# A change to a kernel

A Trainium2 kernel in raw Bass. Each change is traced through the code before it is run; then its result is given, and at the end why.

## The inputs

From the reference program:

~~~python
kernel_name = 'mk_conv_attn_hybrid_d2_conv_nhwc512_r4_eaf68a'
~~~

The reference program's inputs, by name, type and shape:

~~~text
x: float32 [16, 16, 16, 128]
L0_conv_w_qkv: float32 [1536, 128]
L0_conv_pos_embedding: float32 [15, 15]
L0_conv_w_out: float32 [128, 512]
L0_conv_b_out: float32 [128]
L1_attn_w_qkv: float32 [128, 384]
L1_attn_b_qkv: float32 [384]
L1_attn_w_out: float32 [128, 128]
L1_attn_b_out: float32 [128]
L1_ffn_router_w: float32 [8, 128]
L1_ffn_router_b: float32 [8]
L1_ffn_fc1_w: float32 [8, 512, 128]
L1_ffn_fc1_b: float32 [8, 512]
L1_ffn_fc2_w: float32 [8, 128, 256]
L1_ffn_fc2_b: float32 [8, 128]
~~~

## The kernel

This version passes the check below. Parts that the changes do not touch are left out, as marked.

~~~python
import numpy as np
import concourse.bass as bass
from concourse import mybir
from contextlib import ExitStack
B, C = 16, 128
TOK = 256
NTOK = B * TOK
H0, D0 = 16, 32
NCH = H0 * D0 // 128
WIN = 64
NWIN = TOK // WIN
H1, D1 = 8, 16
PAD1 = 32
QK1 = 2 * C
W1COLS = 2 * QK1 + H1 * PAD1
E, HID, TOPK = 8, 256, 2
NFC = E * HID // 128
TS = 256
NS = TS // 128
REGION = NTOK
NULL_ROW = E * REGION
NT = (TOPK * NTOK - E) // TS + E
ROW = C + 2
WT = 4 * 128 + 2 * C + 5
STG = 4
XB = 6
YB = 3
GRP = 512
NGRP = NTOK // GRP
MAXT = NTOK // TS
PBUFS = 4
AU, BU = 4, 8
GU = 10
QUAD = 4
PTBUFS = 6
GATHER_AWAKE = 32
SCALE0 = D0 ** -0.5
SCALE1 = C ** -0.5
EPS = 1e-5
C0_DMAS, C1_DMAS, F_DMAS = (2 + NCH) * 16, 8 * 16, 16
GN_FIRST = B // 4
class Image:
    def __init__(self, j, half, par):
        self.j, self.half, self.par = j, half, par
    def cols(self, width):
        return slice(self.j * width, (self.j + 1) * width)
def wait(eng, sem, value):
    if value <= 0:
        return
    eng.wait_ge(sem, value)
def chunk_use(n):
    return n + n // NCH
def value_use(pr):
    return (NCH + 1) * pr + NCH
def steps_back(J, prev, n, back):
    k = n - back
    if k >= 0:
        return [] if J is None else [(J, k)]
    return [] if prev is None else [(prev, k + BU)]
def four_heads(J, prev, n):
    return [(x, k - QUAD + 1) for x, k in steps_back(J, prev, n, 3)] if n % QUAD == 2 else []
def turned(J, prev, n):
    if n % 2:
        return []
    u = n // 2 - 1
    return [(x, u % AU) for x in ((J if u >= 0 else prev),) if x is not None]
def applied(J, prev, n):
    return turned(J, prev, n - 1) if n % 2 else []
def collected(J, prev, n):
    if n % 2:
        return []
    return applied(J, prev, n - 1) if n else ([] if prev is None else [(prev, 2)])
def values_made(G, A, n):
    if n % NCH:
        return []
    return [(x, (n // NCH - 1) % 2) for x in ((G if n else A),) if x is not None]
def hybrid_kernel(nc, x_tok, x_ch, w0, wo0, bo0, pos, mask, ident_d, gmat_d, sel_d, iota_d,
                  w1, bq1, bk1, bv1, wo1, bo1, rw, rb, f1, f1b, f2, f2b, out):
    f32, f32r, u32 = mybir.dt.float32, mybir.dt.float32r, mybir.dt.uint32
    ALU, ACT, AX = mybir.AluOpType, mybir.ActivationFunctionType, mybir.AxisListType
    ctx = ExitStack()
    with ctx:
        def sb(name, shape, dt=f32):
            return ctx.enter_context(nc.sbuf_tensor(name, shape, dt))
        def sem(name):
            return ctx.enter_context(nc.semaphore(name))
        def sem2(name):
            return [sem(f"{name}{p}") for p in range(2)]
        ident = sb("ident", [128, 128])
        t2f = sb("t2f", [C, TOK])
# ... lines 91 to 93 left out
        bias0 = sb("bias0", [128, 2, 8, 8])
        half = sb("half", [128, B])
        wo0s = sb("wo0s", [128, NCH, C])
        bo0s = sb("bo0s", [128, 2, C])
# ... lines 98 to 118 left out
        tn2 = sb("tn2", [128, 2, 2, C])
        rec = sb("rec", [128, 2, 2, 2, ROW])
        lg = sb("lg", [128, 2, E])
        mx8 = sb("mx8", [128, 2, 8])
# ... lines 123 to 131 left out
        slotf = sb("slotf", [128, 2, 2])
        slot = sb("slot", [128, 2, 2, 2], u32)
        o1 = sb("o1", [128, 2, TOK])
        t1b = sb("t1b", [128, 2, 2, C])
        t2 = sb("t2", [128, 2, C])
        st2, mv2, rs2 = sb("st2", [128, 2, 6]), sb("mv2", [128, 2, 2]), sb("rs2", [128, 2])
        with ExitStack() as first:
            def sf(name, shape):
                return first.enter_context(nc.sbuf_tensor(name, shape, f32))
# ... lines 141 to 148 left out
        def sa_(name, shape, dt=f32):
            return attention.enter_context(nc.sbuf_tensor(name, shape, dt))
# ... lines 151 to 215 left out
        slots = nc.dram_tensor("slots", (NULL_ROW + TS, ROW), f32).ap()
        ysl = nc.dram_tensor("ysl", (TOPK * NTOK + NT * TS, C), f32).ap()
        def bank(name):
            return ctx.enter_context(nc.psum_tensor(name, [128, 512], f32))
        pG, pM, pSA, pSB, pTA, pTB, pOA, pOB = (bank(n) for n in ("pG", "pM", "pSA", "pSB", "pTA", "pTB", "pOA", "pOB"))
        d_x = [sem(f"d_x{n}") for n in range(4)]
        d_c0 = sem("d_c0")
        d_c1 = sem("d_c1")
        d_gm, d_w0, d_wv = sem("d_gm"), sem("d_w0"), sem("d_wv")
        d_mask = sem("d_mask")
        d_pos = sem("d_pos")
        d_fw, d_f = sem("d_fw"), sem("d_f")
        z_half, z_kv, z_k1 = sem("z_half"), sem2("z_kv"), sem("z_k1")
        c_w0h, c_w0l, c_wvh, c_wvl, c_w1s, c_w1h, c_w1l, c_bq, c_bias = (
            sem(n) for n in ("c_w0h", "c_w0l", "c_wvh", "c_wvl", "c_w1s", "c_w1h", "c_w1l", "c_bq", "c_bias"))
        gn_st, gn_ag, gn_sq, gn_e2, gn_mm, gn_cp, gn_q, gn_v, gn_eps, gn_pow = (
            sem(n) for n in ("gn_st", "gn_ag", "gn_sq", "gn_e2", "gn_mm", "gn_cp", "gn_q", "gn_v", "gn_eps", "gn_pow"))
        x_c, x_s, x_h, x_l = sem("x_c"), sem("x_s"), sem("x_h"), sem("x_l")
        g_mm, g_ev = sem("g_mm"), sem("g_ev")
        sa_mm, sa_add, sa_max, sa_sub, sa_exp, sa_sum, sa_rcp, sa_nrm = (
            sem(n) for n in ("sa_mm", "sa_add", "sa_max", "sa_sub", "sa_exp", "sa_sum", "sa_rcp", "sa_nrm"))
        ta_mm, ta_ev, oa_mm, oa_ev = (sem(n) for n in ("ta_mm", "ta_ev", "oa_mm", "oa_ev"))
        sb_mm, sb_max, sb_exp, sb_rcp, sb_nrm = (sem(n) for n in ("sb_mm", "sb_max", "sb_exp", "sb_rcp", "sb_nrm"))
        tb_mm, tb_ev, ob_mm, ob_ev = (sem(n) for n in ("tb_mm", "tb_ev", "ob_mm", "ob_ev"))
        xt_dma = [sem("xt_dma0"), sem("xt_dma1")]
        k1_dma = [sem("k1_dma0"), sem("k1_dma1")]
        m_xb, m_o, m_t, m_st, m_ag, m_eps, m_pow, m_tn, m_T, m_hi, m_lo, m_k, m_khi, m_klo, m_q, m_qhi, m_qlo = (
            sem(n) for n in ("m_xb", "m_o", "m_t", "m_st", "m_ag", "m_eps", "m_pow", "m_tn", "m_T", "m_hi", "m_lo",
                             "m_k", "m_khi", "m_klo", "m_q", "m_qhi", "m_qlo"))
        m_v, m_vev, m_tb = (sem(n) for n in ("m_v", "m_vev", "m_tb"))
        r_o, r_t, r_st, r_ag, r_eps, r_pow, r_tn, r_T, r_f, r_lg, r_lgev, r_two = (
            sem(n) for n in ("r_o", "r_t", "r_st", "r_ag", "r_eps", "r_pow", "r_tn", "r_T", "r_f",
                             "r_lg", "r_lgev", "r_two"))
        res_dma = sem("res_dma")
        q_top, q_d, q_exp, q_both, q_den, q_fin, q_w2, q_a1, q_pos, q_place, q_slot, q_mine = (
            sem(n) for n in ("q_top", "q_d", "q_exp", "q_both", "q_den", "q_fin", "q_w2", "q_a1", "q_pos", "q_place",
                             "q_slot", "q_mine"))
        slot_dma = sem2("slot_dma")
        z_pool, z_later = sem("z_pool"), sem("z_later")
        z_slot = sem2("z_slot")
        t_tot, t_mm, t_cnt, t_drow, t_dexp, t_valid, t_chain = (
            sem(n) for n in ("t_tot", "t_mm", "t_cnt", "t_drow", "t_dexp", "t_valid", "t_chain"))
        x_dma = [sem(f"x_dma{n}") for n in range(XB)]
        y_dma = [sem(f"y_dma{n}") for n in range(YB)]
        y_in = [sem(f"y_in{n}") for n in range(NGRP // 2)]
        o_dma = sem("o_dma")
        e_w, e_x, e_xT, e_h1, e_h2, e_sil, e_gat, e_y, y_ev, y_T, y_w, e_dst, o_one, o_two = (
            sem(n) for n in ("e_w", "e_x", "e_xT", "e_h1", "e_h2", "e_sil", "e_gat", "e_y", "y_ev", "y_T", "y_w",
                             "e_dst", "o_one", "o_two"))
        zeros_d = sel_d.rearrange("p k -> (p k)")[64 * E * 128:64 * E * 128 + TOK * ROW]
        slots_v = slots[0:NULL_ROW, :].rearrange("(e b r) c -> e b (r c)", e=E, b=B)
        ysl_v = ysl[0:TOPK * NTOK, :].rearrange("(k g s p) c -> k g p s c", k=TOPK, g=NGRP, p=128)
        out_v = out.rearrange("(g s p) c -> g p s c", g=NGRP, p=128)
        xt_v = x_tok.rearrange("(b s p) c -> p b s c", s=2, p=128)
        pos_t = pos.tensor
        w0v = w0[:, 2 * H0 * D0:3 * H0 * D0]
        LAGS = (2, 1, 0, -1, -2, -3, -4, -5)
        def peeled(i):
            return [Image(i + lag, (i + lag) // 2, (i + lag) % 2) if 0 <= i + lag < B else None for lag in LAGS]
        def pipeline(iteration, after=None):
            for i in range(-2, B + 5):
                iteration(*peeled(i))
                if after is not None:
                    after(i)
        def draining(A, M, Bm):
            if A is None and M is not None and M.j == B - 1:
                return 0
            return 1 if M is None and Bm is not None else None
        def rows_landed(eng):
            for b in range(YB):
                eng.wait_ge(y_dma[b], 16 * NS * ((NT - 1 - b) // YB + 1))
        def projection(J, use):
            return pM if J.j < 2 and use % 2 else pG
        def projection_read(J, use):
            return J.j * GU + use - (1 if J.j < 2 else 0)
        GN_PARTS = (range(0, GN_FIRST), range(GN_FIRST, B))
        block = ctx.enter_context(nc.Block())
        @block.sync
        def _(sp):
            sp.dma_start(xch[:, 0:NTOK // 4], x_ch[:, 0:NTOK // 4]).then_inc(d_x[0], 16)
            sp.dma_start(xch[:, NTOK // 4:NTOK // 2], x_ch[:, NTOK // 4:NTOK // 2]).then_inc(d_x[1], 16)
            sp.dma_start(masks[:, :, :, :], mask.rearrange("p (r x y) -> p r x y", r=2, x=8)).then_inc(d_mask, 16)
            for qx in range(8):
                for r in range(2):
                    p = r * WIN + qx * 8
                    sp.dma_start(posr[p:p + 8, :, :],
                                bass.AP(tensor=pos_t, offset=(7 - qx) * 15, ap=[[1, 8], [15, 8], [1, 8]]))\
                     .then_inc(d_pos, 16)
            sp.dma_start(xch[:, NTOK // 2:3 * NTOK // 4], x_ch[:, NTOK // 2:3 * NTOK // 4]).then_inc(d_x[2], 16)
            sp.dma_start(xch[:, 3 * NTOK // 4:NTOK], x_ch[:, 3 * NTOK // 4:NTOK]).then_inc(d_x[3], 16)
            sp.dma_start(ident[:, :], ident_d).then_inc(d_c0, 16)
            for c in range(NCH):
                sp.dma_start(wo0s[c * D0:(c + 1) * D0, :, :],
                             wo0[c * 128:(c + 1) * 128, :].rearrange("(r d) o -> d r o", d=D0)).then_inc(d_c0, 16)
            sp.dma_start(bo0s[:, :, :], bo0.partition_broadcast(128)).then_inc(d_c0, 16)
            sp.dma_start(wo1s[:, :, :], wo1.rearrange("(g p) c -> p g c", p=128)).then_inc(d_c1, 16)
            sp.dma_start(bo1s[:, :, :], bo1.partition_broadcast(128)).then_inc(d_c1, 16)
            sp.dma_start(w1s, w1).then_inc(d_c1, 16)
            sp.dma_start(bq1s[:, :], bq1).then_inc(d_c1, 16)
            sp.dma_start(bk1s[:, :], bk1).then_inc(d_c1, 16)
            sp.dma_start(bv1s[:, :], bv1).then_inc(d_c1, 16)
            sp.dma_start(rws[:, :], rw).then_inc(d_c1, 16)
            sp.dma_start(rbs[:, :, :], rb.partition_broadcast(128)).then_inc(d_c1, 16)
            sp.dma_start(iota[:, :], iota_d).then_inc(d_f, 16)
            def iteration(X, G, A, M, Bm, R, L, K):
                if A is not None:
                    wait(sp, m_t, A.j - 1)
                if A is not None:
                    sp.dma_start(xt[:, A.par, :, :],
                                 xt_v[:, A.j:A.j + 1, :, :].rearrange("p b s c -> p (b s) c"))\
                      .then_inc(xt_dma[A.par], 16)
                if L is not None:
                    wait(sp, z_slot[L.par], L.half * 16)
                    sp.dma_start(slots_v[:, L.j:L.j + 1, :].rearrange("e b n -> e (b n)"),
                                 zeros_d.partition_broadcast(E)).then_inc(z_slot[L.par], 16)
                if R is not None:
                    sp.wait_ge(r_t, R.j + 1)
                    sp.dma_start(res2[:, R.cols(TOK)], t2[:, :, :].rearrange("p s c -> p (s c)")).then_inc(res_dma, 16)
                if M is not None:
                    wait(sp, m_klo, M.j + 1)
                    if M.j < 2:
                        sp.wait_ge(z_k1, M.j + 1)
                    for h in range(8):
                        rows = slice(D1 * h, D1 * h + D1)
                        sp.dma_start(kbd1[M.par][rows, :, :, h % 4, :].bitcast(f32), kst1[rows, :, :, :].bitcast(f32))\
                          .then_inc(k1_dma[M.par], 16)
            def after(i):
                if i == B:
                    sp.wait_ge(sa_mm, B * AU)
                    sp.wait_ge(oa_mm, B * AU)
                    sp.dma_start(fw[:, :, 0:4 * 128], f1.rearrange("p (e k) -> p e k", e=E)).then_inc(d_fw, 16)
                    sp.dma_start(fw[:, :, 4 * 128:4 * 128 + 2 * C], f2.rearrange("p (e k) -> p e k", e=E)).then_inc(d_fw, 16)
                    sp.dma_start(fw[:, :, WT - 5:WT - 1], f1b.rearrange("p (e k) -> p e k", e=E)).then_inc(d_fw, 16)
                    sp.dma_start(fw[:, :, WT - 1], f2b.rearrange("e c -> c e"), allow_slow_non_contiguous=True)\
                      .then_inc(d_fw, 16)
            pipeline(iteration, after)
            sp.wait_ge(z_slot[0], 16 * (B // 2))
            sp.dma_start(slots[NULL_ROW:NULL_ROW + TS, :].rearrange("(a r) c -> a (r c)", a=2),
                         zeros_d[0:TS * ROW // 2].partition_broadcast(2)).then_inc(z_slot[0], 16)
            sp.wait_ge(z_slot[0], 16 * (B // 2) + 16)
            sp.wait_ge(t_drow, 1)
            for p in range(2):
                sp.wait_ge(slot_dma[p], 4 * 16 * (B // 2))
            for t in range(NT):
                if t >= XB:
                    sp.wait_ge(y_w, t - XB + 1)
                row = sp.value_load(t_row[0:1, t:t + 1], min_val=0, max_val=NULL_ROW)
                sp.dma_start(xt2[:, t % XB, :, :], slots[bass.ds(row, TS), :].rearrange("(s p) c -> p s c", p=128))\
                  .then_inc(x_dma[t % XB], 16)
            rows_landed(sp)
            for g in range(NGRP):
                sp.dma_start(yc[:, 0, g, :].rearrange("p (s c) -> p s c", c=C), ysl_v[0, g]).then_inc(y_in[g // 2], 16)
            for g in range(NGRP):
                sp.wait_ge(o_two, g + 1)
                sp.dma_start(out_v[g], yc[:, 0, g, :].rearrange("p (s c) -> p s c", c=C)).then_inc(o_dma, 16)
            sp.wait_ge(o_dma, 16 * NGRP)
        @block.gpsimd
        def _(pool):
            pool.memset(half[:, :], -0.5).then_inc(z_half, 1)
            pool.wait_ge(z_half, 1)
            pool.memset(v0[:, 0, :, :, :, :, :], 0.0).then_inc(z_kv[0], 1)
            pool.memset(ones[:, :], 1.0).then_inc(z_pool, 1)
            def group_roots(part):
                t = slice(GN_PARTS[part].start, GN_PARTS[part].stop)
                pool.wait_ge(gn_eps, part + 1)
                pool.tensor_tensor(grs[:, t], gsq[:, t], half[:, t], ALU.pow).then_inc(gn_pow, 1)
                pool.wait_ge(gn_pow, part + 1)
            group_roots(0)
            def iteration(X, G, A, M, Bm, R, L, K):
                if X is not None and X.j == GN_FIRST:
                    group_roots(1)
                if X is not None and X.j == 1:
                    pool.memset(v0[:, 1, :, :, :, :, :], 0.0).then_inc(z_kv[1], 1)
                    pool.memset(ahead[:, :, :], 0.0)
                    pool.memset(both[:, :, :, :], 0.0).then_inc(z_pool, 1)
                    pool.iota(laterf[:, :], [[1, 128]], base=0, channel_multiplier=-1).then_inc(z_pool, 1)
                    pool.iota(tokid[:, :, :], [[128, 2 * B], [NTOK, 2]], base=0, channel_multiplier=1).then_inc(z_pool, 1)
                    pool.iota(ebase[:, :], [[REGION, E]], base=0, channel_multiplier=0,
                              allow_small_or_imprecise_dtypes=True).then_inc(z_pool, 1)
                    pool.iota(step_n[:, :], [[TS, MAXT]], base=0, channel_multiplier=0, allow_small_or_imprecise_dtypes=True)
                    pool.iota(tile_n[:, :], [[1, NT]], base=0, channel_multiplier=0, allow_small_or_imprecise_dtypes=True)
                    pool.iota(row_n[:, :], [[128, NS]], base=0, channel_multiplier=1, allow_small_or_imprecise_dtypes=True)
                    pool.iota(spare[:, :, :], [[TS, NT], [128, NS]], base=TOPK * NTOK, channel_multiplier=1,
                              allow_small_or_imprecise_dtypes=True)
                    pool.iota(upto[:, :, :], [[1, E], [-1, E]], base=0, channel_multiplier=0,
                              allow_small_or_imprecise_dtypes=True).then_inc(z_pool, 1)
                if X is not None and X.j in (2, 3):
                    pool.memset(kbd1[X.par][:, :, :, :, :].bitcast(f32), 0.0).then_inc(z_k1, 1)
                for n in range(8):
                    if n == 0 and M is not None:
                        if M.j == 0:
                            pool.wait_ge(d_c0, C0_DMAS)
                        pool.wait_ge(xt_dma[M.par], M.half * 16 + 16)
                        pool.tensor_tensor(xt[:, M.par, :, :], xt[:, M.par, :, :], bo0s[:, :, :],
                                           ALU.add).then_inc(m_xb, 1)
                    if n == 4 and M is not None:
                        pool.wait_ge(m_eps, M.j + 1)
                        pool.tensor_tensor(rs1[:, :], rs1[:, :], half[:, 0:2], ALU.pow).then_inc(m_pow, 1)
                    if n == 5 and M is not None:
                        pool.wait_ge(m_t, M.j + 1)
                        wait(pool, r_t, M.j - 1)
                        pool.tensor_tensor(t1b[:, M.par, :, :], t1[:, :, :], bo1s[:, :, :], ALU.add).then_inc(m_tb, 1)
                    if n == 6 and R is not None:
                        pool.wait_ge(r_eps, R.j + 1)
                        pool.tensor_tensor(rs2[:, :], rs2[:, :], half[:, 0:2], ALU.pow).then_inc(r_pow, 1)
                    if n == 3 and K is not None:
                        pool.wait_ge(q_place, K.j + 1)
                        wait(pool, q_fin, K.j * 3)
                        pool.tensor_tensor(mine[:, :, :, :], chose[:, :, :, :],
                                           place[:, :, :].unsqueeze(1).to_broadcast([128, 2, 2, E]), ALU.mult).then_inc(q_mine, 1)
                    if n == 6 and L is not None:
                        pool.wait_ge(q_top, L.j * 3 + 3)
                        wait(pool, q_a1, L.j)
                        wait(pool, q_pos, L.j - 1)
                        pool.tensor_tensor(both[:, L.par, :, :], chose[:, 0, :, :], chose[:, 1, :, :], ALU.add).then_inc(q_both, 1)
                    if n == 6 and K is not None:
                        pool.wait_ge(r_two, K.j + 1)
                        pool.wait_ge(z_slot[K.par], K.half * 16 + 16)
                        pool.wait_ge(q_w2, K.j + 1)
                        pool.wait_ge(q_slot, K.j + 1)
                    if n == (7 if Bm is not None else 4) and L is not None:
                        if L.j == 0:
                            pool.wait_ge(z_pool, 4)
                        pool.wait_ge(r_tn, L.j + 1)
                        wait(pool, slot_dma[L.par], L.half * 64)
                    if Bm is not None:
                        b = n % PBUFS
                        pool.wait_ge(sb_rcp, Bm.j * BU + (n + 1))
                        pool.tensor_tensor(pb[:, b, :, :], pb[:, b, :, :],
                                           rcb[:, b, :].unsqueeze(2).to_broadcast([128, 2, TOK]),
                                           ALU.mult).then_inc(sb_nrm, 1)
                    if A is not None and n % 2 == 1:
                        u = n // 2
                        b = u % 2
                        pool.wait_ge(sa_rcp, A.j * AU + (u + 1))
                        pool.tensor_tensor(pa[:, u, :, :], pa[:, u, :, :],
                                           rca[:, b, :].unsqueeze(2).to_broadcast([128, 8, WIN]),
                                           ALU.mult).then_inc(sa_nrm, 1)
                    if X is not None and n == 0:
                        wait(pool, x_l, X.j)
                        pool.tensor_tensor(xns[:, :], xch[:, X.cols(TOK)],
                                           gsum[:, X.cols(1), 0].to_broadcast([C, TOK]),
                                           ALU.subtract).then_inc(x_c, 1)
                        pool.wait_ge(x_c, X.j + 1)
                        pool.tensor_tensor(xns[:, :], xns[:, :], grs[:, X.cols(1)].to_broadcast([C, TOK]),
                                           ALU.mult).then_inc(x_s, 1)
                    if X is not None and n == 4:
                        pool.wait_ge(x_h, X.j + 1)
                        pool.tensor_tensor(xnl[:, X.par, :], xns[:, :], xnh[:, X.par, :].bitcast(f32),
                                           ALU.subtract).then_inc(x_l, 1)
                    if n == (7 if Bm is not None else 4) and L is not None:
                        for k in range(2):
                            pool.tensor_copy(rec[:, L.par, :, k, 0:C], tn2[:, L.par, :, :])
                        pool.tensor_copy(rec[:, L.par, :, :, C + 1].bitcast(u32),
                                         tokid[:, L.j * 2:L.j * 2 + 2, :])\
                            .then_inc(r_two, 1)
                    if n == 6 and K is not None:
                        for s in range(2):
                            for k in range(2):
                                pool.indirect_dma_start(
                                    slots, bass.IndirectOffsetOnAxis(ap=slot[:, K.par, k, s:s + 1], axis=0),
                                    rec[:, K.par, s, k, :], None).then_inc(slot_dma[K.par], 16)
            pipeline(iteration)
            for t in range(NT):
                pool.wait_ge(e_dst, 2 * t + 2)
                pool.wait_ge(y_w, t + 1)
                for n in range(NS):
                    pool.indirect_dma_start(ysl, bass.IndirectOffsetOnAxis(ap=dst[:, t % YB, n:n + 1], axis=0),
                                            yo[:, t % YB, n, :], None).then_inc(y_dma[t % YB], 16)
            for g in range(NGRP):
                pool.wait_ge(o_one, g + 1)
                pool.tensor_tensor(yc[:, 0, g, :], yc[:, 0, g, :], yc[:, 1, g, :], ALU.add).then_inc(o_two, 1)
        @block.scalar
        def _(a):
            a.dma_start(gmat, gmat_d).then_inc(d_gm, 16)
            a.dma_start(w0s, w0[:, 0:2 * H0 * D0]).then_inc(d_w0, 16)
            a.dma_start(wvs, w0v).then_inc(d_wv, 16)
            a.wait_ge(d_w0, 16)
            a.activation(w0h[:, :], w0s, ACT.Copy).then_inc(c_w0h, 1)
            a.wait_ge(d_wv, 16)
            a.activation(wvh[:, :], wvs, ACT.Copy).then_inc(c_wvh, 1)
            def iteration(X, G, A, M, Bm, R, L, K):
                def keys_or_queries(n):
                    a.wait_ge(g_mm, G.j * GU + (chunk_use(n) + 1))
                    if n < NCH:
                        wait(a, sa_mm, (G.j - 1) * AU)
                        a.activation(k0[:, G.par, n, :], projection(G, chunk_use(n))[:, 0:TOK], ACT.Copy).then_inc(g_ev, 1)
                    else:
                        wait(a, sa_mm, (G.j - 1) * AU)
                        if G.j < 2:
                            a.wait_ge((c_wvl, c_w1l)[G.j], 1)
                        a.activation(q0[:, G.par, n - NCH, :], projection(G, chunk_use(n))[:, 0:TOK], ACT.Copy,
                                     scale=SCALE0).then_inc(g_ev, 1)
                for n in range(8):
                    if Bm is not None and n == 0:
                        a.wait_ge(m_v, Bm.j + 1)
                        wait(a, ob_mm, (Bm.j - 1) * BU)
                        a.activation(v1[:, Bm.par, :, :], pM[:, :].rearrange("p (a b) -> p a b", a=2),
                                     ACT.Copy).then_inc(m_vev, 1)
                    if R is not None and n == 3:
                        a.wait_ge(ob_mm, R.j * BU + BU)
                        wait(a, r_o, R.j)
                        for g in range(2):
                            last = a.activation(o1[:, g, :], pOB[:, g * TOK:(g + 1) * TOK], ACT.Identity,
                                                bias=bv1s[:, g:g + 1])
                        last.then_inc(ob_ev, 1)
                    if M is not None and n == 6:
                        a.wait_ge(m_k, M.j + 1)
                        wait(a, k1_dma[(M.par + 1) % 2],
                             (M.half + M.par) * 128 if M.j > 0 else 0)
                        for g in range(2):
                            last = a.activation(kst1[:, 0, g, :], pM[:, g * TOK:(g + 1) * TOK], ACT.Identity,
                                                bias=bk1s[:, g:g + 1])
                        last.then_inc(m_khi, 1)
                    for J, u in collected(A, M, n):
                        wait(a, oa_mm, J.j * AU + (u + 1))
                        if u == 0:
                            wait(a, m_o, J.j)
                        a.activation(o0[:, u, :], pOA[:, 0:TOK], ACT.Copy).then_inc(oa_ev, 1)
                    for J, pr in values_made(G, A, n):
                        a.wait_ge(g_mm, J.j * GU + (value_use(pr) + 1))
                        if J.j < 2:
                            a.wait_ge(z_kv[J.j], 1)
                        wait(a, oa_mm, (J.j - 1) * AU)
                        for w in range(2):
                            for half_ in range(2):
                                last = a.activation(
                                    v0[WIN * half_:WIN * half_ + WIN, J.par, 2 * pr + w, :, :, half_, :],
                                    projection(J, value_use(pr))[WIN * w:WIN * w + WIN, :]
                                    .rearrange("p (j b r d) -> p j b r d", j=2, b=2, d=D0)[:, :, half_, :, :], ACT.Copy)
                        last.then_inc(g_ev, 1)
                    if M is not None and n == 7:
                        a.wait_ge(m_q, M.j + 1)
                        if M.j == 0:
                            a.wait_ge(c_bq, 1)
                        wait(a, sb_mm, (M.j - 1) * BU)
                        for g in range(2):
                            last = a.activation(q1[:, M.par, g, :], pM[:, g * TOK:(g + 1) * TOK], ACT.Identity,
                                                bias=bq1x[:, g:g + 1])
                        last.then_inc(m_qhi, 1)
                    if M is not None and n == 5:
                        a.wait_ge(m_T, M.j + 1)
                        wait(a, m_v, M.j)
                        a.activation(t1h[:, :], pM[:, 0:TOK], ACT.Copy).then_inc(m_hi, 1)
                    if R is not None and n == 7:
                        a.wait_ge(r_T, R.j + 1)
                        wait(a, r_lg, R.j)
                        a.activation(t2f[:, :], pOA[:, 0:TOK], ACT.Copy).then_inc(r_f, 1)
                    if L is not None and n == 5:
                        a.wait_ge(q_d, L.j + 1)
                        wait(a, q_w2, L.j)
                        a.activation(rexp[:, :, :], rdel[:, :, :], ACT.Exp).then_inc(q_exp, 1)
                    if A is not None and n % 2 == 1:
                        u = n // 2
                        a.wait_ge(sa_sub, A.j * AU + (u + 1))
                        a.activation(pa[:, u, :, :], pa[:, u, :, :], ACT.Exp).then_inc(sa_exp, 1)
                    if G is not None and n % 2 == 1:
                        keys_or_queries(n)
                    if Bm is not None:
                        b = n % PBUFS
                        wait(a, sb_max, Bm.j * BU + (n + 1))
                        wait(a, sb_rcp, Bm.j * BU + (n + 1 - PBUFS))
                        wait(a, tb_mm, Bm.j * BU + (n + 1 - PBUFS))
                        for qc in range(2):
                            last = a.activation(pb[:, b, qc, :], (pSB, pSA)[n % 2][:, qc * TOK:(qc + 1) * TOK], ACT.Exp,
                                                bias=mxb[:, b, qc:qc + 1], accum_out=smb[:, b, qc:qc + 1])
                        last.then_inc(sb_exp, 1)
                    if X is not None and n == 3:
                        wait(a, g_mm, (X.j - 1) * GU)
                        a.wait_ge(x_s, X.j + 1)
                        a.activation(xnh[:, X.par, :], xns[:, :], ACT.Copy).then_inc(x_h, 1)
                    if G is not None and n % 2 == 0:
                        keys_or_queries(n)
                    for J, k in steps_back(Bm, R, n, 2):
                        wait(a, tb_mm, J.j * BU + (k + 1))
                        wait(a, ob_mm, J.j * BU + k + 1 - PTBUFS)
                        a.activation(ptb[:, (J.j * BU + k) % PTBUFS, :, :], pTB[:, :].rearrange("p (a b) -> p a b", a=2),
                                     ACT.Copy).then_inc(tb_ev, 1)
                    for J, u in turned(A, M, n):
                        wait(a, ta_mm, J.j * AU + (u + 1))
                        wait(a, oa_mm, J.j * AU + (u - 1))
                        a.activation(pta[:, u % 2, :], pTA[:, :], ACT.Copy).then_inc(ta_ev, 1)
            def after(i):
                if i == -1:
                    a.wait_ge(d_c1, C1_DMAS)
                    a.activation(w1s[:, 0:QK1], w1s[:, 0:QK1], ACT.Copy, scale=SCALE1).then_inc(c_w1s, 1)
                    a.wait_ge(c_w1s, 1)
                    a.activation(w1h[:, :], w1s, ACT.Copy).then_inc(c_w1h, 1)
                    a.activation(bq1x[:, :], bq1s[:, :], ACT.Copy, scale=SCALE1).then_inc(c_bq, 1)
            pipeline(iteration, after)
            a.wait_ge(ob_mm, B * BU)
            a.wait_ge(r_f, B)
            a.wait_ge(m_v, B)
            a.wait_ge(d_fw, 64)
            a.wait_ge(t_dexp, 1)
            def weights(t):
                if t >= STG:
                    a.wait_ge(y_ev, t - STG + 1)
                e = a.value_load(t_exp[0:1, t:t + 1], min_val=0, max_val=E - 1)
                a.activation(ws[:, t % STG, :], fw[:, bass.ds(e, 1), :].rearrange("p a k -> p (a k)"), ACT.Copy)\
                 .then_inc(e_w, 1)
            def gate(t):
                a.wait_ge(e_w, t + 1)
                a.wait_ge(e_h1, t + 1)
                wait(a, e_gat, t - 1)
                for c in range(2):
                    last = a.activation(sil[:, t % 2, c, :], (pSA, pSB)[t % 2][:, c * TS:(c + 1) * TS], ACT.Silu,
                                        bias=ws[:, t % STG, WT - 5 + c:WT - 4 + c])
                last.then_inc(e_sil, 1)
            def evict(t):
                a.wait_ge(e_y, t + 1)
                wait(a, y_T, t - 1)
                a.activation(yt[:, t % 2, :], (pOB, pOA)[t % 2][:, 0:TS], ACT.Identity,
                             bias=ws[:, t % STG, WT - 1:WT]).then_inc(y_ev, 1)
            weights(0)
            weights(1)
            for t in range(NT + 1):
                if t < NT:
                    gate(t)
                if t > 0:
                    evict(t - 1)
                if t + 2 < NT:
                    weights(t + 2)
            rows_landed(a)
            for g in range(NGRP):
                a.dma_start(yc[:, 1, g, :].rearrange("p (s c) -> p s c", c=C), ysl_v[1, g]).then_inc(y_in[g // 2], 16)
        @block.vector
        def _(v):
# ... lines 644 to 658 left out
            def group_variance(images, part):
                t = slice(images.start, images.stop)
                v.wait_ge(gn_mm, part)
                v.tensor_copy(gsum[:, t, :], pOB[:, 2 * t.start:2 * t.stop].rearrange("p (b t) -> p b t", t=2))\
                 .then_inc(gn_cp, 1)
                v.wait_ge(gn_cp, part)
                v.tensor_tensor(gsq[:, t], gsum[:, t, 0], gsum[:, t, 0], ALU.mult).then_inc(gn_q, 1)
                v.wait_ge(gn_q, part)
                v.tensor_tensor(gsq[:, t], gsum[:, t, 1], gsq[:, t], ALU.subtract).then_inc(gn_v, 1)
                v.wait_ge(gn_v, part)
                v.tensor_scalar(gsq[:, t], gsq[:, t], EPS, None, ALU.add).then_inc(gn_eps, 1)
# ... lines 670 to 684 left out
            def iteration(X, G, A, M, Bm, R, L, K):
                def reciprocal_b(n):
                    b = n % PBUFS
                    v.wait_ge(sb_exp, Bm.j * BU + (n + 1))
                    wait(v, sb_nrm, Bm.j * BU + (n + 1 - PBUFS))
                    v.reciprocal(rcb[:, b, :], smb[:, b, :]).then_inc(sb_rcp, 1)
                for n in range(8):
# ... lines 692 to 723 left out
                    if K is not None and n == 1:
                        v.wait_ge(q_den, K.j + 1)
                        v.wait_ge(r_two, K.j + 1)
                        v.reciprocal(rec[:, K.par, :, 0, C:C + 1], rden[:, :, :]).then_inc(q_fin, 1)
                    if K is not None and n == 2:
                        v.wait_ge(q_fin, K.j * 3 + 2)
                        v.tensor_tensor(rec[:, K.par, :, 1, C:C + 1], rec[:, K.par, :, 0, C:C + 1], rexp[:, :, :],
                                        ALU.mult).then_inc(q_w2, 1)
                    if K is not None and n == 2:
                        v.wait_ge(q_pos, K.j + 1)
# ... lines 734 to 745 left out
                    if K is not None and n == 5:
                        v.wait_ge(q_fin, K.j * 3 + 3)
                        wait(v, slot_dma[K.par], K.half * 64)
                        v.tensor_copy(slot[:, K.par, :, :], slotf[:, :, :]).then_inc(q_slot, 1)
                    if M is not None and n == 7:
                        v.wait_ge(m_qhi, M.j + 1)
# ... lines 752 to 809 left out
                    if R is not None and n == 6:
                        wait(v, r_two, R.j - 1)
                        v.wait_ge(r_pow, R.j + 1)
                        for s in range(2):
# ... lines 814 to 856 left out
            def after(i):
                if i == -1:
                    v.wait_ge(c_w1h, 1)
                    v.tensor_tensor(w1l[:, :], w1s, w1h[:, :].bitcast(f32), ALU.subtract).then_inc(c_w1l, 1)
                    group_variance(GN_PARTS[1], 2)
# ... lines 862 to 918 left out
            def tokens(t):
                v.wait_ge(e_xT, t + 1)
                wait(v, e_h2, t - 1)
                v.tensor_copy(xs[:, t % 2, :], pG[:, 0:TS]).then_inc(e_x, 1)
            def gated(t):
                v.wait_ge(e_h2, t + 1)
                v.wait_ge(e_sil, t + 1)
                wait(v, e_y, t - 1)
                for c in range(2):
                    last = v.scalar_tensor_tensor(act[:, t % 2, c, :], (pTA, pTB)[t % 2][:, c * TS:(c + 1) * TS],
                                                  ws[:, t % STG, WT - 3 + c:WT - 2 + c], sil[:, t % 2, c, :],
                                                  ALU.add, ALU.mult)
                last.then_inc(e_gat, 1)
            def rows_out(t):
                v.wait_ge(x_dma[t % XB], 16 * (t // XB + 1))
                wait(v, y_dma[t % YB], 16 * NS * (t // YB))
                wait(v, e_dst, 2 * t)
                v.tensor_tensor(dsf[:, :], xt2[:, t % XB, :, C + 1].bitcast(u32), valid[:, t, :], ALU.mult)\
                 .then_inc(e_dst, 1)
                v.wait_ge(e_dst, 2 * t + 1)
                v.tensor_tensor(dst[:, t % YB, :], dsf[:, :], unused[:, t, :], ALU.add).then_inc(e_dst, 1)
            def weighted(t):
                v.wait_ge(y_T, t + 1)
                v.tensor_tensor(yo[:, t % YB, :, :], pM[:, 0:TS].rearrange("p (s c) -> p s c", s=NS),
                                xt2[:, t % XB, :, C:C + 1].to_broadcast([128, NS, C]), ALU.mult).then_inc(y_w, 1)
# ... lines 944 to 962 left out
        def _(pe):
            def split_product(out_, wh, wl, xh, xl):
                pe.matmul(out_, wh, xh, start=True, stop=False)
                pe.matmul(out_, wl, xh, start=False, stop=False)
                return pe.matmul(out_, wh, xl, start=False, stop=True)
            def keep_awake(bank, count):
                for _ in range(count):
                    pe.matmul(bank[:, :], w0h[:, 0:128], w0h[:, 0:512], start=True, stop=True)
            def group_means(part):
                images = GN_PARTS[part]
                pe.wait_ge(gn_e2, part + 1)
                pe.matmul(pOB[:, 2 * images.start:2 * images.stop], gmat,
                          gmv[:, images.start:images.stop, :].rearrange("p b t -> p (b t)"),
                          start=True, stop=True).then_inc(gn_mm, 1)
            pe.wait_ge(d_gm, 16)
            group_means(0)
            def iteration(X, G, A, M, Bm, R, L, K):
                def keys_or_queries(n):
# ... lines 981 to 990 left out
                    wait(pe, g_ev, projection_read(G, chunk_use(n)))
                    c = NCH + n if n < NCH else n - NCH
                    split_product(projection(G, chunk_use(n))[:, 0:TOK], w0h[:, c * 128:(c + 1) * 128], w0l[:, c * 128:(c + 1) * 128],
                                  xnh[:, G.par, :], xnl[:, G.par, :]).then_inc(g_mm, 1)
                for n in range(8):
# ... lines 996 to 1003 left out
                    if Bm is not None:
                        if n == 0:
                            pe.wait_ge(m_qlo, Bm.j + 1)
                            pe.wait_ge(k1_dma[Bm.par], Bm.half * 128 + 128)
                        wait(pe, sb_exp, Bm.j * BU + (n - 1))
                        if A is not None and n % 2 == 1:
# ... lines 1010 to 1063 left out
                    if R is not None and n == 4:
                        pe.wait_ge(ob_ev, R.j + 1)
                        if A is not None:
                            pe.wait_ge(oa_ev, A.j * AU + 1)
                        else:
                            pe.wait_ge(oa_ev, B * AU)
                            pe.wait_ge(r_f, R.j)
# ... lines 1071 to 1075 left out
                    if M is not None and n in (5, 6):
                        if n == 5:
                            pe.wait_ge(m_lo, M.j + 1)
                            if M.j == 0:
                                pe.wait_ge(c_w1l, 1)
                        else:
                            pe.wait_ge(m_klo, M.j + 1)
                        for g in range(2):
                            c = (QK1 if n == 5 else 0) + g * 128
                            mm = split_product(pM[:, g * TOK:(g + 1) * TOK], w1h[:, c:c + 128], w1l[:, c:c + 128],
                                               t1h[:, :], t1l[:, :])
                        mm.then_inc(m_k if n == 5 else m_q, 1)
                    for J, u in applied(A, M, n):
                        if u == 0:
# ... lines 1090 to 1103 left out
                    if M is not None and n == 2:
                        pe.wait_ge(oa_ev, M.j * AU + AU)
                        if L is not None:
                            pe.wait_ge(r_lgev, L.j + 1)
                        else:
                            wait(pe, m_vev, M.j)
                        if K is not None:
# ... lines 1111 to 1116 left out
                    for J, u in turned(A, M, n):
                        if J.j == 0:
                            keep_awake(pSB, 12 if u == 0 else 2)
                        wait(pe, sa_nrm, J.j * AU + (u + 1))
                        wait(pe, ta_ev, J.j * AU + u)
# ... lines 1122 to 1153 left out
                    if L is not None and n == 1:
                        pe.wait_ge(r_f, L.j + 1)
                        if Bm is not None:
                            pe.wait_ge(m_vev, Bm.j + 1)
                        else:
                            wait(pe, r_lgev, L.j)
                            wait(pe, r_f, L.j + 1)
# ... lines 1161 to 1180 left out
            def turn_tokens(t):
                pe.wait_ge(x_dma[t % XB], 16 * (t // XB + 1))
                wait(pe, e_x, t)
                for n in range(NS):
                    mm = pe.transpose(pG[:, n * 128:(n + 1) * 128], xt2[:, t % XB, n, 0:C], ident[:, :])
                mm.then_inc(e_xT, 1)
            def hidden(t, first_piece, bank, done):
                for c in range(2):
                    w = slice((first_piece + c) * 128, (first_piece + c + 1) * 128)
                    mm = pe.matmul(bank[:, c * TS:(c + 1) * TS], ws[:, t % STG, w], xs[:, t % 2, :],
                                   start=True, stop=True)
                mm.then_inc(done, 1)
            def projected(t):
                y = (pOB, pOA)[t % 2]
                pe.wait_ge(e_gat, t + 1)
                wait(pe, y_ev, t - 1)
                for c in range(2):
                    w = slice(4 * 128 + c * C, 4 * 128 + (c + 1) * C)
                    mm = pe.matmul(y[:, 0:TS], ws[:, t % STG, w], act[:, t % 2, c, :], start=(c == 0), stop=(c == 1))
                mm.then_inc(e_y, 1)
            def turn_rows(t):
                pe.wait_ge(y_ev, t + 1)
                if t == 0:
                    pe.wait_ge(t_cnt, 1)
                wait(pe, y_w, t)
                for n in range(NS):
                    mm = pe.transpose(pM[:, n * 128:(n + 1) * 128], yt[:, t % 2, n * 128:(n + 1) * 128], ident[:, :])
                mm.then_inc(y_T, 1)
# ... lines 1209 to 1225 left out
def kernel(x, L0_conv_w_qkv, L0_conv_pos_embedding, L0_conv_w_out, L0_conv_b_out, L1_attn_w_qkv, L1_attn_b_qkv,
# ... lines 1227 to 1230 left out
    def host(a):
        return np.asarray(a)
    xr = np.roll(host(x), (-4, -4), axis=(1, 2))
    xw = xr.reshape(B, 2, 8, 2, 8, C).transpose(0, 1, 3, 2, 4, 5).reshape(NTOK, C)
    q = np.arange(WIN)
# ... lines 1236 to 1246 left out
    iota = np.tile(np.arange(E, dtype=np.float32), (128, 1))
    def padded(a):
        a = a.reshape((H1, D1) + a.shape[1:])
        return np.concatenate([a, np.zeros_like(a)], axis=1).reshape((H1 * PAD1,) + a.shape[2:])
    w1 = host(L1_attn_w_qkv)
    bq = host(L1_attn_b_qkv)
    def twice(a):
        a = a.reshape(a.shape[:-1] + (2, 1, 64))
        return np.concatenate([a, a], axis=-2).reshape(a.shape[:-3] + (QK1,))
    arrays = {
        "x_tok": xw,
# ... lines 1258 to 1266 left out
        "iota": iota,
        "w1": np.concatenate([twice(w1[:, :C]), twice(w1[:, C:2 * C]), padded(w1[:, 2 * C:].T).T], axis=1),
        "bq1": twice(bq[0:C]).reshape(2, C).T,
        "bk1": twice(bq[C:2 * C]).reshape(2, C).T,
# ... lines 1271 to 1282 left out
    args = [nc.dram_tensor(n, a.shape, mybir.dt.from_np(a.dtype), kind="ExternalInput").ap()
            for n, a in arrays.items()]
    out = nc.dram_tensor("out_dram", (NTOK, C), mybir.dt.float32, kind="ExternalOutput").ap()
    hybrid_kernel(nc, *args, out)
    y = run_bass_kernel_spmd(nc, [arrays], core_ids=[0]).results[0]["out_dram"]
    y = y.reshape(B, 2, 2, 8, 8, C).transpose(0, 1, 3, 2, 4, 5).reshape(B, 16, 16, C)
    return np.roll(y, (4, 4), axis=(1, 2))
~~~

## The check

Each version is built for the chip and then run in the instruction-level simulator with its race detector on. The run must end, and the outputs must be finite and agree with the reference within bounds. A version can fail by a data race, a semaphore race, a deadlock, NaN or inf, wrong values, a read of memory that it has not written, or a refusal by the build. The simulator fills memory that was never written with NaN and refuses most reads of bytes that still belong to an earlier tile.

## Change 1, to the kernel above

~~~diff
--- before.py
+++ after.py
@@ -381,6 +381,17 @@
                 pool.tensor_tensor(grs[:, t], gsq[:, t], half[:, t], ALU.pow).then_inc(gn_pow, 1)
                 pool.wait_ge(gn_pow, part + 1)
             group_roots(0)
+            def sent(K):
+                return Image(K.j - 1, (K.j - 1) // 2, (K.j - 1) % 2) if K is not None and K.j > 0 else None
+            def scatter_ready(J):
+                pool.wait_ge(r_two, J.j + 1)
+                pool.wait_ge(z_slot[J.par], J.half * 16 + 16)
+                pool.wait_ge(q_w2, J.j + 1)
+                pool.wait_ge(q_slot, J.j + 1)
+            def scatter(J, s, k):
+                pool.indirect_dma_start(
+                    slots, bass.IndirectOffsetOnAxis(ap=slot[:, J.par, k, s:s + 1], axis=0),
+                    rec[:, J.par, s, k, :], None).then_inc(slot_dma[J.par], 16)
             def iteration(X, G, A, M, Bm, R, L, K):
                 if X is not None and X.j == GN_FIRST:
                     group_roots(1)
@@ -428,11 +439,11 @@
                         wait(pool, q_a1, L.j)
                         wait(pool, q_pos, L.j - 1)
                         pool.tensor_tensor(both[:, L.par, :, :], chose[:, 0, :, :], chose[:, 1, :, :], ALU.add).then_inc(q_both, 1)
-                    if n == 6 and K is not None:
-                        pool.wait_ge(r_two, K.j + 1)
-                        pool.wait_ge(z_slot[K.par], K.half * 16 + 16)
-                        pool.wait_ge(q_w2, K.j + 1)
-                        pool.wait_ge(q_slot, K.j + 1)
+                    if n == 2 and sent(K) is not None:
+                        scatter_ready(sent(K))
+                    if n == 3 and sent(K) is not None:
+                        scatter(sent(K), 0, 1)
+                        scatter(sent(K), 1, 0)
                     if n == (7 if Bm is not None else 4) and L is not None:
                         if L.j == 0:
                             pool.wait_ge(z_pool, 4)
@@ -469,12 +480,15 @@
                         pool.tensor_copy(rec[:, L.par, :, :, C + 1].bitcast(u32),
                                          tokid[:, L.j * 2:L.j * 2 + 2, :])\
                             .then_inc(r_two, 1)
-                    if n == 6 and K is not None:
+                    if n == 2 and sent(K) is not None:
+                        scatter(sent(K), 0, 0)
+                    if n == 4 and sent(K) is not None:
+                        scatter(sent(K), 1, 1)
+                    if n == 6 and K is not None and K.j == B - 1:
+                        scatter_ready(K)
                         for s in range(2):
                             for k in range(2):
-                                pool.indirect_dma_start(
-                                    slots, bass.IndirectOffsetOnAxis(ap=slot[:, K.par, k, s:s + 1], axis=0),
-                                    rec[:, K.par, s, k, :], None).then_inc(slot_dma[K.par], 16)
+                                scatter(K, s, k)
             pipeline(iteration)
             for t in range(NT):
                 pool.wait_ge(e_dst, 2 * t + 2)
~~~

### Trace

1. The diff, hunk by hunk.
 - Hunk 1 adds three gpsimd helpers. `sent(K)` is the image K.j-1, or None for K.j = 0. `scatter_ready(J)` holds four waits (r_two, z_slot, q_w2, q_slot). `scatter(J, s, k)` is one indirect DMA from rec to DRAM slots, with offsets from slot, adding 16 to slot_dma[J.par].
 - Hunk 2 removes the four waits for K at n = 6. It adds `scatter_ready(sent(K))` at n = 2 and scatters (0,1) and (1,0) at n = 3, all ahead of the block that waits on slot_dma.
 - Hunk 3 replaces the four scatters of K at n = 6. Scatter (0,0) is now at n = 2 and scatter (1,1) at n = 4, both after the rec copies. At n = 6 the image B-1 = 15 is sent whole.

2. Which image is sent in which iteration. LAGS gives Bm.j = i-2, R.j = i-3, L.j = i-4 and K.j = i-5, so sent(K).j = i-6. The loop is `for i in range(-2, B + 5)`, that is i = -2..20.
 - At i = 5, K.j = 0 and nothing is sent.
 - At i = 6, K.j = 1 and image 0 is sent.
 - At i = 12, image 6 is sent.
 - At i = 20, K.j = 15, so image 14 is sent at n = 2..4 and image 15 at n = 6.
 Each image is sent once, with four DMAs adding 64. Each parity totals 8 * 64 = 512, which matches the SP wait `4 * 16 * (B // 2)`. The counts agree, provided the loop reaches its end.

3. Are the removed waits still in force for the moved DMAs? `scatter_ready(J)` at n = 2 precedes scatter (0,0) at n = 2 in the text of the body, and the others come later. For J = 0 it asks r_two >= 1, z_slot[0] >= 16, q_w2 >= 1 and q_slot >= 1. For J = 15 it asks r_two >= 16, z_slot[1] >= 128, q_w2 >= 16 and q_slot >= 16. VectorE makes q_w2 for J at its n = 2 and q_slot at its n = 5, one iteration before `scatter_ready` for every J except 15. The producers are therefore waited for by value, and the data and the offsets are complete before each DMA. This closes.

4. Does VectorE overwrite slot or rec while the later DMAs still read them? For K it writes slot[K.par] after `wait(v, slot_dma[K.par], K.half * 64)`. In iteration i the DMAs in progress are for K.j-1, of the other parity. Image K.j-2 was issued in iteration i-1, and the wait counts it: K.j = 4 asks for 128, which is images 0 and 2. The columns of rec are written after `v.wait_ge(r_two, K.j + 1)`, and gpsimd raises r_two only after its own slot_dma wait for that parity. Both reuses are ordered by full completion counts.

5. Does z_slot now become ambiguous? In the iteration that sends J, SP may issue the zero fill for L.j = J+2 on the same parity. SP first waits for z_slot at L.half * 16 = J.half * 16 + 16, exactly the value the gpsimd wait needs. No later increment can supply that value before the earlier fill has completed. The fill of block J+2 covers rows of a later image. The placement arithmetic is partly left out, so the row numbers themselves are not checked here, but the moved DMAs take the same offsets. Nothing in the printed lines opens a semaphore race.

6. The reuse of rec by gpsimd for L. The block is guarded by `if n == (7 if Bm is not None else 4) and L is not None`, and it contains `wait(pool, slot_dma[L.par], L.half * 64)`. The image of that parity just before L is L.j-2 = i-6, which is exactly `sent(K)`. The wait therefore needs all four DMAs that this iteration issues. Are they all issued before it on the same queue?
 - First trip, i = 6: Bm.j = 4, L.j = 2, sent image 0. The wait is at n = 7 and asks slot_dma[0] >= 64. Image 0 was issued at n = 2 (one), n = 3 (two) and n = 4 (one). This is satisfied.
 - Middle trip, i = 12: L.j = 8, sent image 6. The wait at n = 7 asks 256, which is images 0, 2, 4 and 6. This is satisfied.
 - i = 17: Bm.j = 15 is the last live Bm, L.j = 13, sent image 11. The wait at n = 7 asks slot_dma[1] >= 384, which is six images. This is satisfied.

7. The draining trips, where Bm is None. At i = 18, Bm.j would be 16, so Bm is None. L.j = 14 (half 7, par 0), K.j = 13 and the sent image is 12 (par 0). The wait moves to n = 4 and asks slot_dma[0] >= 7 * 64 = 448. Issued by then on slot_dma[0]:
 - images 0, 2, 4, 6, 8 and 10 give 6 * 64 = 384;
 - image 12 gives (0,0) at n = 2 and (0,1), (1,0) at n = 3, which is 48.
 The total is 432. The missing 16 is `scatter(sent(K), 1, 1)` under `if n == 4`.

8. Could that DMA stand ahead of the wait within n = 4? The order of the body is: the n = 2 and n = 3 additions; then the block with `pool.wait_ge(r_tn, L.j + 1)` and `wait(pool, slot_dma[L.par], L.half * 64)`; then the Bm, A and X work; then the rec copies; and only then `if n == 4 and sent(K) is not None: scatter(sent(K), 1, 1)`. The wait comes first. Both instructions belong to the gpsimd stream, where the sequencer takes the wait before it reaches the DMA. The Trainium skill on DMA says that a semaphore wait happens on the issuing sequencer before dispatch, so the later DMA cannot be issued past it.

9. Could another engine supply the 16? The printed increments of slot_dma are only the gpsimd scatters. SP and VectorE only wait on it. Image 14 also feeds slot_dma[0], but it is sent at i = 20, later in the same stuck stream. The value stays at 432 against 448 on every schedule, and no timing helps.

10. What follows from the stop. gpsimd never raises r_two for image 14. VectorE's K = 14 work waits on `r_two`, SP waits at the end for slot_dma at 512, and the expert phase never gets its scattered rows. The run cannot end. The other draining trips, i = 19 and i = 20, have the same shape for L = 15 and for no L, but they are not reached.

11. Weighing. Steps 3 to 5 show the delayed DMAs ordered against their producers and against buffer reuse, so no data race or semaphore race is shown before the stop. Operands, shapes and memory are those of the old DMA, so no build refusal over an operand is shown. The certain fault is steps 7 to 9: at i = 18 the gpsimd stream waits for a count whose last 16 it would issue itself a few instructions later. The forecast is a deadlock.

Verdict before the run: it deadlocks (chance of passing: 2 in 100).

### Result

The version deadlocked.

~~~text
DeadlockException: Deadlock detected!
simulate(): machine quiescent with 23 timeline(s) still parked — deadlock:
  core 0 I-14824: parked on SemWait { wait: SyncWait { sync_type: semaphore, id: 193, ant_name: Some("r_tn"), wait_mode: sem_ge_imm, wait_value: Some(16), wait_reg: None }, receive_overhead_ns: 29 }
  core 0 I-1960: parked on SemWait { wait: SyncWait { sync_type: semaphore, id: 212, ant_name: Some("slot_dma0"), wait_mode: sem_ge_imm, wait_value: Some(448), wait_reg: None }, receive_overhead_ns: 35 }
  core 0 I-337: parked on SemWait { wait: SyncWait { sync_type: semaphore, id: 221, ant_name: Some("t_drow"), wait_mode: sem_ge_imm, wait_value: Some(1), wait_reg: None }, receive_overhead_ns: 0 }
[cut]
~~~

## Trying a fix

Steps 7 to 9 found it: the message's slot_dma0 wait for 448 is gpsimd's for L.j = 14 at i = 18, with 432 issued. Only scatter (1,1) need precede that wait. L.j = 15 at i = 19 has the same slip on slot_dma1, mended by the same move.

~~~diff
--- before.py
+++ after.py
@@ -445,4 +445,6 @@
                         scatter(sent(K), 0, 1)
                         scatter(sent(K), 1, 0)
+                    if n == 4 and sent(K) is not None:
+                        scatter(sent(K), 1, 1)
                     if n == (7 if Bm is not None else 4) and L is not None:
                         if L.j == 0:
@@ -483,6 +485,4 @@
                     if n == 2 and sent(K) is not None:
                         scatter(sent(K), 0, 0)
-                    if n == 4 and sent(K) is not None:
-                        scatter(sent(K), 1, 1)
                     if n == 6 and K is not None and K.j == B - 1:
                         scatter_ready(K)
~~~

At i = 18 and i = 19 all four scatters now precede the n = 4 wait, so its 448 can be reached. The moved DMA still follows scatter_ready at n = 2, and each parity still totals 512. At i = 20 image 15 waits for q_slot 16, whose VectorE wait needs only images through 13. The remaining risk is a fault hidden in the last trips or in the left-out lines; it looks small. Chance of passing: 91 in 100.

The patched version passed the check.

The pass confirms that the fourth scatter stood on the wrong side of the wait; the patched version was not run on a chip. The patch cures the fault and keeps the spread over n = 2 to 4. It gives up issuing `scatter(sent(K), 1, 1)` behind the Bm and X arithmetic of n = 4. Moving the 4 to 5 in both L guards, that of the wait and that of the rec copies, would likely do too (untried). "Only scatter (1,1)" is loose: 448 needs all four, and three already preceded.

## Why change 1 failed

The rule comes from the code and from the Trainium skill's page on DMA: a DMA's semaphore wait is held on the issuing sequencer, so a stream cannot wait for an increment that it issues further on. Before the change, the same wait needed image i-6, whose four scatters were issued at n = 6 of iteration i-1, so even the earlier n = 4 position was safe. A chip would hang too (not run).

The trace in hindsight. The forecast was right. Steps 7 and 8 decided it. The message confirms the awaited count; the count issued is taken from the code.

Step 10 has one false place and two loose ones. It says i = 19 and i = 20 "have the same shape", but at i = 20 L.j would be 16, so L is None and the block with the wait is skipped; only i = 19 shares the fault. The wait in "SP waits at the end for slot_dma at 512" is in the code, but SP's `sp.wait_ge(t_drow, 1)` comes earlier, and a t_drow wait, likely SP's, is what is parked. VectorE's K = 14 wait on `r_two` is in the code too, but it belongs to i = 19, and VectorE cannot pass `v.wait_ge(r_pow, R.j + 1)` at i = 18, because gpsimd does not reach n = 6 there. The parked r_tn wait for 16 likely follows from that; the increment is left out.

Step 5 left the row placement open because it is partly left out; the patched version's pass settles it for the simulator.

To carry over. When DMAs are delayed or spread over the slots of a software-pipelined body, check each wait on their semaphore in the same engine's stream at every position its guard can take, the draining trips included, and count what is issued before it.
